# A change to a kernel

A Trainium2 kernel in Tile. Each change is traced through the code before it is run; then its result is given, and at the end why.

## The inputs

From the reference program:

~~~python
kernel_name = 'mk_conv_preact_d4_conv_nchw128_4a3cc7'
~~~

The reference program's inputs, by name, type and shape:

~~~text
x: float32 [8, 128, 64, 64]
L0_conv_conv_w: float32 [64, 64, 3, 3]
L0_conv_conv_b: float32 [64]
L0_conv_expand_w: float32 [64, 128]
L0_conv_concat_w: float32 [128, 64]
L0_conv_concat_b: float32 [64]
L0_conv_ln_g: float32 [64]
L0_conv_ln_b: float32 [64]
L0_conv_in_w: float32 [64, 256]
L0_conv_in_b: float32 [256]
L0_conv_conv1d_w: float32 [3, 128]
L0_conv_conv1d_b: float32 [128]
L0_conv_xproj_w: float32 [128, 36]
L0_conv_dt_w: float32 [4, 128]
L0_conv_dt_b: float32 [128]
L0_conv_A_log: float32 [128, 16]
L0_conv_D_ssm: float32 [128]
L0_conv_out_w: float32 [128, 64]
L0_conv_out_b: float32 [64]
L1_conv_w_down: float32 [128, 128, 9]
L1_conv_w_up: float32 [128, 128, 9]
L1_conv_w_right: float32 [128, 128, 9]
L1_conv_w_left: float32 [128, 128, 9]
L2_conv_w1: float32 [128, 128, 5, 1]
L2_conv_w3: float32 [128, 1, 3, 1]
L2_conv_w4: float32 [128, 3, 1, 8]
L3_conv_offset_w: float32 [27, 128, 3, 3]
L3_conv_offset_b: float32 [27]
L3_conv_dcn_w: float32 [128, 128, 3, 3]
L3_conv_dcn_b: float32 [128]
L3_conv_gamma: float32 [128]
L3_conv_beta: float32 [128]
~~~

## The kernel

This version passes the check below. Parts that the changes do not touch are left out, as marked.

~~~python
from contextlib import ExitStack
import numpy as np
import concourse.bass as bass
import concourse.tile as tile
from concourse import mybir
from concourse._compat import with_exitstack
from concourse.masks import make_identity
F32 = mybir.dt.float32
I32 = mybir.dt.int32
AF = mybir.ActivationFunctionType
ALU = mybir.AluOpType
PSUM = bass.MemoryType.PSUM
DRAM = bass.MemoryType.DRAM
P = 128
B, C, H, W = 8, 128, 64, 64
HW = H * W
NB2 = B // 2
GC, D, DI, N, R, KC = 64, 64, 128, 16, 4, 3
T = 512
TR = T // W
NCH = HW // T
KK = 9
SIDE = H + 3
NT = HW // P
@with_exitstack
def conv_preact_kernel(ctx: ExitStack, tc: tile.TileContext, a: dict, out: bass.AP):
    nc = tc.nc
# ... lines 28 to 34 stand in the diff
    make_identity(nc, ident)
    gmat = const.tile([P, P], F32, name="gmat")
    nc.gpsimd.memset(gmat, 0.25)
    gview = gmat.rearrange("p (g q) -> p g q", q=4)
    nc.gpsimd.affine_select(
        out=gview, in_=gview, pattern=[[-4, 32], [0, 4]], compare_op=ALU.is_ge,
        fill=0.0, base=0, channel_multiplier=1,
    )
    nc.gpsimd.affine_select(
        out=gview, in_=gview, pattern=[[4, 32], [0, 4]], compare_op=ALU.is_ge,
        fill=0.0, base=3, channel_multiplier=-1,
# ... lines 46 to 54 stand in the diff
    def group_stats(src, psum, tag):
        st = small.tile([P, 8, 6], F32, name="gn_st")
        for i in range(8):
            nc.vector.bn_stats(st[:, i, :], src[:, i * 512 : (i + 1) * 512])
        mv = small.tile([P, 2], F32, name="gn_mv")
        nc.vector.bn_aggr(mv, st.rearrange("p a s -> p (a s)"))
        ps = psum.tile([P, 512], F32, tag=tag, name="gn_ps")
        nc.tensor.matmul(ps[:, 0:1], lhsT=gmat, rhs=mv[:, 0:1], start=True, stop=True)
        gm = small.tile([P, 1], F32, name="gn_mean")
        nc.vector.tensor_copy(gm, ps[:, 0:1])
        dm = small.tile([P, 1], F32, name="gn_dm")
        nc.vector.tensor_sub(dm, mv[:, 0:1], gm)
        vv = small.tile([P, 1], F32, name="gn_vv")
        nc.vector.scalar_tensor_tensor(vv, dm, dm, mv[:, 1:2], ALU.mult, ALU.add)
        nc.tensor.matmul(ps[:, 1:2], lhsT=gmat, rhs=vv, start=True, stop=True)
        sd = small.tile([P, 1], F32, name="gn_sd")
        nc.scalar.activation(sd, ps[:, 1:2], AF.Sqrt, bias=eps)
        rs = small.tile([P, 1], F32, name="gn_rs")
        nc.vector.reciprocal(rs, sd)
# ... lines 74 to 249 stand in the diff
    with ExitStack() as ctx:
        wp = ctx.enter_context(tc.tile_pool(name="l1w", bufs=1))
        pp = ctx.enter_context(tc.tile_pool(name="l1ps", bufs=2, space=PSUM))
        for name in ("w_down", "w_up", "w_right", "w_left"):
            w = wp.tile([P, K, P], F32, name=name)
            nc.sync.dma_start(w, a[name])
            if name in ("w_down", "w_up"):
                views = [v.rearrange("p b (h w) -> p b h w", w=W) for v in X]
            else:
                views = [v.rearrange("p b (h w) -> p b w h", w=W) for v in X]
            reverse = name in ("w_up", "w_left")
            for s in range(1, H):
                cur = H - 1 - s if reverse else s
                prev = cur + 1 if reverse else cur - 1
                for i, v in enumerate(views):
                    ps = pp.tile([P, NB2, W], F32, tag=f"ps{i}", name=f"ps{i}")
                    for k in [PAD] + [k for k in range(K) if k != PAD]:
                        c0, c1 = max(0, PAD - k), min(W, W + PAD - k)
                        nc.tensor.matmul(
                            ps[:, :, c0:c1],
                            lhsT=w[:, k, :],
                            rhs=v[:, :, prev, c0 + k - PAD : c1 + k - PAD],
                            start=(k == PAD),
                            stop=(k == K - 1),
                        )
                    nc.vector.scalar_tensor_tensor(
                        v[:, :, cur, :], ps, 0.0, v[:, :, cur, :], ALU.max, ALU.add
                    )
def layer2_and_samples(tc, a, ident, slot, x1d, x3d, tables, group_stats, rows):
    nc = tc.nc
    with ExitStack() as ctx:
        wp = ctx.enter_context(tc.tile_pool(name="l2w", bufs=1))
        w2 = ctx.enter_context(tc.tile_pool(name="l2", bufs=2))
        pp = ctx.enter_context(tc.tile_pool(name="l2ps", bufs=4, space=PSUM))
        po = ctx.enter_context(tc.tile_pool(name="l2om", bufs=1, space=PSUM))
        w1 = wp.tile([P, 5, P], F32, name="w1")
        nc.sync.dma_start(w1, a["w1"])
        w3 = wp.tile([P, 3], F32, name="w3")
        nc.sync.dma_start(w3, a["w3"])
        w4s = wp.tile([P, 3, 8], F32, name="w4s")
        nc.sync.dma_start(w4s, a["w4"])
        w4 = wp.tile([P, 3, P], F32, name="w4")
        for k in range(3):
            nc.vector.tensor_copy(
                w4[:, k, :].rearrange("p (i g) -> p i g", g=8),
                w4s[:, k, :].unsqueeze(1).to_broadcast([P, 16, 8]),
            )
        offw = wp.tile([P, KK, 3 * KK], F32, name="offw")
        nc.sync.dma_start(offw, a["offset_w"])
        offb = wp.tile([3 * KK, 1], F32, name="offb")
        nc.sync.dma_start(offb, a["offset_b"])
        base_i = wp.tile([P, NT, 3, 3, 2], I32, name="base_i")
        for half in range(2):
            sl = slice(half * 64, half * 64 + 64)
            nc.gpsimd.iota(
                base_i[sl, :, :, :, 0], pattern=[[2, NT], [1, 3], [0, 3]],
                base=half - 1, channel_multiplier=0,
            )
            nc.gpsimd.iota(
                base_i[sl, :, :, :, 1], pattern=[[0, NT], [0, 3], [1, 3]],
                base=-1, channel_multiplier=1,
            )
        base = wp.tile([P, NT, 2 * KK], F32, name="base")
        nc.vector.tensor_copy(base, base_i.rearrange("p t i j c -> p t (i j c)"))
        zero = wp.tile([SIDE, 2, C], F32, name="zero")
        nc.gpsimd.memset(zero, 0.0)
        for b in range(B):
            tab = tables[b].rearrange("(y x) (q c) -> x y q c", x=SIDE, c=C)
            for q in range(4):
                gone = []
                for d in (q // 2, q % 2):
                    gone.append([(0, 2 - d), (2 - d + H, SIDE)])
                for y0, y1 in gone[0]:
                    nc.sync.dma_start(tab[:, y0:y1, q, :], zero[:, 0 : y1 - y0, :])
                yv = slice(2 - q // 2, 2 - q // 2 + H)
                for x0, x1 in gone[1]:
                    nc.sync.dma_start(
                        tab[x0:x1, yv, q, :].rearrange("x y c -> y x c"),
                        zero[0:H, 0 : x1 - x0, :],
                    )
        t1 = wp.tile([P, H + 2, W], F32, name="t1")
        nc.gpsimd.memset(t1, 0.0)
        for b in range(B):
            xb = slot(b)
            x3b = rows(xb)
            for q in range(NCH):
                s = slice(q * T, q * T + T)
                x1 = w2.tile([P, T], F32, name="x1")
                nc.sync.dma_start(x1, x1d[b][:, s])
                nc.gpsimd.tensor_add(xb[:, s], xb[:, s], x1)
            gm, rs = group_stats(xb, pp, "ps")
            xf = w2.tile([P, HW], F32, tag="xn", name="xn2", bufs=1)
            nc.vector.tensor_scalar(xf, xb, gm, rs, ALU.subtract, ALU.mult)
            xn = rows(xf)
            for g in range(NCH):
                r0 = g * TR
                ps = pp.tile([P, TR, W], F32, tag="ps", name="ps_t1")
                for k in (2, 0, 1, 3, 4):
                    o0, o1 = max(0, 2 - k - r0), min(TR, H + 2 - k - r0)
# ... lines 349 to 357 left out
            for g in range(NCH):
                r0 = g * TR
# ... lines 360 to 366 left out
                ps = pp.tile([P, TR, W], F32, tag="ps", name="ps_t4")
                for k in (1, 0, 2):
                    dx = 2 * (k - 1)
                    c0, c1 = max(0, -dx), min(W, W - dx)
# ... lines 371 to 378 left out
                xg = x3b[:, r0 : r0 + TR, :]
                nc.gpsimd.tensor_add(xg, xg, t3)
            nc.sync.dma_start(x3d[b], xb)
            gm, rs = group_stats(xb, pp, "ps")
            xf = w2.tile([P, HW], F32, tag="xn", name="xn3", bufs=1)
            nc.vector.tensor_scalar(xf, xb, gm, rs, ALU.subtract, ALU.mult)
            xn = rows(xf)
            tab = tables[b].rearrange("(y x) (q c) -> x y q c", x=SIDE, c=C)
            for t0 in range(0, NT, 4):
                ps = pp.tile([P, 4, P], F32, tag="ps", name="ps_tok")
# ... lines 389 to 393 left out
                for q in range(4):
                    dy, dx = q // 2, q % 2
# ... lines 396 to 403 left out
            for g in range(NCH):
                r0 = g * TR
                ps = pp.tile([P, TR, W], F32, tag="ps", name="ps_off")[0 : 3 * KK]
                for k in [4] + [k for k in range(KK) if k != 4]:
                    dy, dx = k // 3 - 1, k % 3 - 1
                    o0, o1 = max(0, -(r0 + dy)), min(TR, H - r0 - dy)
                    c0, c1 = max(0, -dx), min(W, W - dx)
# ... lines 411 to 450 left out
            mask = w2.tile([P, NT, KK], F32, name="mask", bufs=1)
# ... lines 452 to 462 left out
def layer3(tc, a, ident, eps, slot, x3d, tables, y_out):
    nc = tc.nc
    PAIR = 2
    G3, WT = 3, 8
    with ExitStack() as ctx:
        wp = ctx.enter_context(tc.tile_pool(name="l3w", bufs=1))
# ... lines 469 to 474 left out
        st = wp.tile([P, B * NCH, 6], F32, name="bn_st")
        with tc.tile_pool(name="l3m", bufs=1) as mp, tc.tile_pool(name="l3", bufs=2) as w2, tc.tile_pool(
            name="l3ps", bufs=2, space=PSUM
        ) as pp, tc.tile_pool(name="l3pr", bufs=1, space=PSUM) as pr_pool:
# ... lines 479 to 488 left out
            def sample(b, t, k0, wps, samp, col):
                idx, _ = views[b]
                got = w2.tile([P, G3, 4, C], F32, name="got", bufs=7)
                for k in range(G3):
                    nc.gpsimd.indirect_dma_start(
# ... lines 494 to 496 left out
                        in_offset=bass.IndirectOffsetOnAxis(ap=idx[:, t, k0 + k : k0 + k + 1], axis=0),
                    )
                prod = pr_pool.tile([P, 2, T], F32, name="prod")
                prod = prod[:, :, 0 : G3 * C].rearrange("p q (k c) -> p k q c", c=C)
                def weights(q0):
                    w = wps[:, t % WT, k0 : k0 + G3, q0 : q0 + 2]
                    return w.unsqueeze(3).to_broadcast([P, G3, 2, C])
# ... lines 504 to 507 left out
                ps = pp.tile([P, G3, P], F32, name="ps_s")
                for k in range(G3):
                    for q in range(2):
                        nc.tensor.matmul(
                            ps[:, k, :], lhsT=got[:, k, q, :], rhs=ident, start=(q == 0), stop=(q == 1)
                        )
                nc.scalar.copy(samp[:, k0 : k0 + G3, col : col + P], ps)
            def convolve(b, t0, samp):
                ps = pp.tile([P, PAIR * P], F32, name="ps_o")
                for k in range(KK):
                    nc.tensor.matmul(
                        ps, lhsT=dcn_w[:, k, :], rhs=samp[:, k, :], start=(k == 0), stop=(k == KK - 1)
                    )
                nc.scalar.activation(
                    slot(b)[:, t0 * P : (t0 + PAIR) * P], ps, AF.Identity, bias=dcn_b
                )
            with tc.manual_schedule():
# ... lines 525 to 527 left out
                for b in range(B):
                    _, wgt = views[b]
                    for t0 in range(0, NT, PAIR):
                        if t0 == NT // 2 and b + 1 < B:
                            begin(b + 1)
                        if t0 % WT == 0:
                            wps = pp.tile([P, WT, KK, 4], F32, name="wps")
                            nc.scalar.copy(wps, wgt[:, t0 : t0 + WT, :, :])
                        samp = w2.tile([P, KK, PAIR * P], F32, name="samp")
                        for j in range(PAIR):
                            for k0 in range(0, KK, G3):
                                sample(b, t0 + j, k0, wps, samp, j * P)
                                for work in later.pop(step, ()):
                                    work()
                                step += 1
                        later.setdefault(step + 1, []).append(
                            lambda b=b, t0=t0, samp=samp: convolve(b, t0, samp)
                        )
                        if (t0 + PAIR) * P % T == 0:
                            g = (t0 + PAIR) * P // T - 1
                            later.setdefault(step + 4, []).append(
                                lambda b=b, g=g: nc.vector.bn_stats(
                                    st[:, b * NCH + g, :], slot(b)[:, g * T : (g + 1) * T]
# ... lines 551 to 555 left out
        mv = wp.tile([P, 2], F32, name="bn_mv")
        nc.vector.bn_aggr(mv, st.rearrange("p a s -> p (a s)"))
        sc = wp.tile([P, 1], F32, name="bn_sc")
        nc.scalar.activation(sc, mv[:, 1:2], AF.Sqrt, bias=eps)
        nc.vector.reciprocal(sc, sc)
        nc.vector.tensor_mul(sc, sc, gamma)
        with tc.tile_pool(name="l3e", bufs=4) as ep:
            E = 2 * T
            for b in range(B):
                for g in range(HW // E):
                    s = slice(g * E, (g + 1) * E)
                    x3 = ep.tile([P, E], F32, name="x3")
                    nc.sync.dma_start(x3, x3d[b][:, s])
                    v = slot(b)[:, s]
                    nc.vector.tensor_scalar(v, v, mv[:, 0:1], sc, ALU.subtract, ALU.mult)
                    nc.scalar.activation(v, v, AF.Identity, bias=beta)
                    nc.vector.scalar_tensor_tensor(v, v, 0.1, v, ALU.mult, ALU.max)
                    nc.gpsimd.tensor_add(x3, x3, v)
                    nc.scalar.dma_start(y_out[b][:, s], x3)
def layouts(i):
    col = lambda v: v.reshape(-1, 1)
    return {
# ... lines 578 to 593 stand in the diff
        "D_ssm": col(i["L0_conv_D_ssm"]),
        "out_w": i["L0_conv_out_w"],
        "out_b": col(i["L0_conv_out_b"]),
        "w_down": i["L1_conv_w_down"].transpose(1, 2, 0),
        "w_up": i["L1_conv_w_up"].transpose(1, 2, 0),
        "w_right": i["L1_conv_w_right"].transpose(1, 2, 0),
        "w_left": i["L1_conv_w_left"].transpose(1, 2, 0),
        "w1": i["L2_conv_w1"].reshape(C, C, 5).transpose(1, 2, 0),
        "w3": i["L2_conv_w3"].reshape(C, 3),
        "w4": i["L2_conv_w4"].reshape(C, 3, 8),
        "offset_w": i["L3_conv_offset_w"].reshape(3 * KK, C, KK).transpose(1, 2, 0),
        "offset_b": col(i["L3_conv_offset_b"]),
        "dcn_w": i["L3_conv_dcn_w"].reshape(C, C, KK).transpose(1, 2, 0),
        "dcn_b": col(i["L3_conv_dcn_b"]),
        "gamma": col(i["L3_conv_gamma"]),
        "beta": col(i["L3_conv_beta"]),
    }
def kernel(**inputs):
    import concourse.bacc as _bacc
    from concourse.bass_utils import run_bass_kernel_spmd as _run
    nc = _bacc.Bacc("TRN2", target_bir_lowering=False, num_devices=1)
    arrays, args = {}, {}
    for name, v in layouts({k: np.asarray(v) for k, v in inputs.items()}).items():
        v = np.ascontiguousarray(v)
        arrays[f"in_{name}"] = v
        args[name] = nc.dram_tensor(f"in_{name}", v.shape, mybir.dt.from_np(v.dtype), kind="ExternalInput").ap()
    out = nc.dram_tensor("out", (B, C, H, W), F32, kind="ExternalOutput").ap()
# ... lines 621 to 623 left out
~~~

## The check

Each version is built for the chip and then run in the instruction-level simulator with its race detector on. The run must end, and the outputs must be finite and agree with the reference within bounds. A version can fail by a data race, a semaphore race, a deadlock, NaN or inf, wrong values, a read of memory that it has not written, or a refusal by the build. The simulator fills memory that was never written with NaN and refuses most reads of bytes that still belong to an earlier tile. Tile gives a tile its slot at its first write; tiles of one tag take their slots in the order in which the code first writes them, while other ready work may be reordered; a deadlock over slots is found when the kernel is built.

## Change 1, to the kernel above

~~~diff
--- before.py
+++ after.py
@@ -28,7 +28,6 @@
     x_in = a["x"].rearrange("b c h w -> b c (h w)")
     y_out = out.rearrange("b c h w -> b c (h w)")
     const = ctx.enter_context(tc.tile_pool(name="const", bufs=1))
-    big = ctx.enter_context(tc.tile_pool(name="big", bufs=1))
     small = ctx.enter_context(tc.tile_pool(name="small", bufs=2))
     dram = ctx.enter_context(tc.tile_pool(name="dram", bufs=1, space=DRAM))
     ident = const.tile([P, P], F32, name="ident")
@@ -46,9 +45,6 @@
     )
     eps = const.tile([P, 1], F32, name="eps")
     nc.gpsimd.memset(eps, 1e-5)
-    X = [big.tile([P, NB2, HW], F32, name=f"X{i}") for i in range(2)]
-    def slot(b):
-        return X[b // NB2][:, b % NB2, :]
     x1d = [dram.tile([C, HW], F32, name=f"x1d{b}") for b in range(B)]
     x3d = [dram.tile([C, HW], F32, name=f"x3d{b}") for b in range(B)]
     tables = [dram.tile([SIDE * SIDE, 4 * C], F32, name=f"table{b}") for b in range(B)]
@@ -74,176 +70,438 @@
         return gm, rs
     def rows(ap):
         return ap.rearrange("p (r w) -> p r w", w=W)
+    norm1 = const.tile([P, B, 2], F32, name="norm1")
+    layer0(tc, a, ident, gmat, x_in, x1d, norm1)
+    big = ctx.enter_context(tc.tile_pool(name="big", bufs=1))
+    X = [big.tile([P, NB2, HW], F32, name=f"X{i}") for i in range(2)]
+    def slot(b):
+        return X[b // NB2][:, b % NB2, :]
     for b in range(B):
-        nc.sync.dma_start(slot(b), x_in[b])
-    layer0(tc, a, slot, x1d, group_stats, rows)
+        nc.sync.dma_start(slot(b), x1d[b])
+        nc.vector.tensor_scalar(
+            slot(b), slot(b), norm1[:, b, 0:1], norm1[:, b, 1:2], ALU.subtract, ALU.mult
+        )
     layer1(tc, a, X)
     layer2_and_samples(tc, a, ident, slot, x1d, x3d, tables, group_stats, rows)
     layer3(tc, a, ident, eps, slot, x3d, tables, y_out)
-def layer0(tc, a, slot, x1d, group_stats, rows):
+def layer0(tc, a, ident, gmat, x_in, x1d, norm1):
     nc = tc.nc
+    CH = 2 * T
+    CR = CH // W
+    NCK = HW // CH
     with ExitStack() as ctx:
         wp = ctx.enter_context(tc.tile_pool(name="l0w", bufs=1))
         w2 = ctx.enter_context(tc.tile_pool(name="l0", bufs=2))
-        pb = ctx.enter_context(tc.tile_pool(name="l0bc", bufs=4, space=PSUM))
-        pm = ctx.enter_context(tc.tile_pool(name="l0ps", bufs=4, space=PSUM))
-        def load(name, shape, src):
+        pbc = ctx.enter_context(tc.tile_pool(name="l0bc", bufs=2, space=PSUM))
+        py = ctx.enter_context(tc.tile_pool(name="l0y", bufs=1, space=PSUM))
+        pcv = ctx.enter_context(tc.tile_pool(name="l0cv", bufs=2, space=PSUM))
+        pg = ctx.enter_context(tc.tile_pool(name="l0g", bufs=1, space=PSUM))
+        def load(name, shape, *parts):
             t = wp.tile(shape, F32, name=name)
-            nc.sync.dma_start(t, src)
+            for sl, src in parts:
+                nc.sync.dma_start(t[sl], src)
             return t
-        expand_w = load("expand_w", [D, 2 * D], a["expand_w"])
-        concat_w = load("concat_w", [2 * D, D], a["concat_w"])
-        in_w = load("in_w", [D, 2 * DI], a["in_w"])
-        xproj_w = load("xproj_w", [DI, R + 2 * N], a["xproj_w"])
-        dt_w = load("dt_w", [R, DI], a["dt_w"])
-        concat_b = load("concat_b", [D, 1], a["concat_b"])
-        ln_g = load("ln_g", [D, 1], a["ln_g"])
-        ln_b = load("ln_b", [D, 1], a["ln_b"])
-        in_b = load("in_b", [DI, 2], a["in_b"])
-        c1_w = load("c1_w", [DI, KC], a["conv1d_w"])
-        c1_b = load("c1_b", [DI, 1], a["conv1d_b"])
-        dt_b = load("dt_b", [DI, 1], a["dt_b"])
-        d_ssm = load("d_ssm", [DI, 1], a["D_ssm"])
-        a_neg = load("a_neg", [DI, N], a["A_log"])
-        nc.scalar.activation(a_neg, a_neg, AF.Exp)
-        nc.vector.tensor_scalar_mul(a_neg, a_neg, -1.0)
-        eps64 = wp.tile([D, 1], F32, name="eps64")
-        nc.gpsimd.memset(eps64, 1e-5)
-        conv = wp.tile([P, 9, P], F32, name="conv")
-        nc.gpsimd.memset(conv, 0.0)
-        nc.sync.dma_start(conv[GC:P, :, GC:P], a["conv_w"])
-        out_w = wp.tile([DI, P], F32, name="out_w")
-        nc.gpsimd.memset(out_w, 0.0)
-        nc.sync.dma_start(out_w[:, 0:D], a["out_w"])
-        eye = wp.tile([D, P], F32, name="eye")
-        nc.gpsimd.memset(eye, 1.0)
-        nc.gpsimd.affine_select(
-            out=eye, in_=eye, pattern=[[-1, P]], compare_op=ALU.is_equal,
-            fill=0.0, base=0, channel_multiplier=1,
-        )
-        bias = wp.tile([P, 1], F32, name="bias")
-        nc.sync.dma_start(bias[0:D, :], a["out_b"])
-        nc.sync.dma_start(bias[GC:P, :], a["conv_b"])
-        avg = wp.tile([D, D], F32, name="avg")
-        nc.gpsimd.memset(avg, 1.0 / D)
-        def product(lhsT, rhs, m=P):
-            ps = pm.tile([P, T], F32, tag="ps", name="ps")
-            nc.tensor.matmul(ps[0:m, :], lhsT=lhsT, rhs=rhs, start=True, stop=True)
-            return ps[0:m, :]
-        for b in range(B):
-            xb = slot(b)
-            gm, rs = group_stats(xb, pm, "ps")
-            xn_old = xs_old = carry_old = None
-            for g in range(NCH):
-                r0 = g * TR
-                xn = w2.tile([P, TR + 2, W], F32, name="xn")
-                if g:
-                    nc.gpsimd.tensor_copy(xn[:, 0, :], xn_old[:, TR, :])
-                n_rows = TR + (g < NCH - 1)
-                nc.vector.tensor_scalar(
-                    xn[:, 1 : 1 + n_rows, :], rows(xb)[:, r0 : r0 + n_rows, :], gm, rs,
-                    ALU.subtract, ALU.mult,
+        ALL, LO, HI = slice(0, P), slice(0, 64), slice(64, P)
+        both = lambda src: ((LO, src), (HI, src))
+        expand_t = load("expand_t", [P, D], (ALL, a["expand_t"]))
+        concat_w = load("concat_w", [P, D], (ALL, a["concat_w"]))
+        in_w = load("in_w", [P, 2 * DI], *both(a["in_w"]))
+        xproj_w = load("xproj_w", [DI, R + 2 * N], (ALL, a["xproj_w"]))
+        xdt_t = load("xdt_t", [R, DI], (slice(0, R), a["xdt_t"]))
+        dt_w = load("dt_w", [R, DI], (slice(0, R), a["dt_w"]))
+        concat_b = load("concat_b", [P, 1], *both(a["concat_b"]))
+        ln_g = load("ln_g", [P, 1], *both(a["ln_g"]))
+        ln_b = load("ln_b", [P, 1], *both(a["ln_b"]))
+        in_b = load("in_b", [DI, 2], (ALL, a["in_b"]))
+        c1_w = load("c1_w", [DI, KC], (ALL, a["conv1d_w"]))
+        c1_rows = load("c1_rows", [P, KC * DI], (ALL, a["conv1d_rows"].to_broadcast([P, KC * DI])))
+        c1_b = load("c1_b", [DI, 1], (ALL, a["conv1d_b"]))
+        dt_b = load("dt_b", [DI, 1], (ALL, a["dt_b"]))
+        d_ssm = load("d_ssm", [DI, 1], (ALL, a["D_ssm"]))
+        a_neg = load("a_neg", [DI, N], (ALL, a["A_log"]))
+        conv = load("conv", [P, 9, GC], (HI, a["conv_w"]))
+        out_w = load("out_w", [DI, D], (ALL, a["out_w"]))
+        out_b = load("out_b", [P, 1], *both(a["out_b"]))
+        bias = [
+            load("bias0", [P, 1], (HI, a["conv_b"])),
+            load("bias1", [P, 1], (LO, a["conv_b"])),
+        ]
+        with tc.manual_schedule():
+            nc.scalar.preload_act_table_set("natural_log_exp_and_others")
+            nc.vector.tensor_add(bias[0][LO], out_b[LO], concat_b[LO])
+            nc.vector.tensor_add(bias[1][HI], out_b[HI], concat_b[HI])
+            eps = wp.tile([P, 1], F32, name="eps0")
+            nc.gpsimd.memset(eps, 1e-5)
+            def ps_g(name):
+                return pg.tile([P, T], F32, tag="g", name=name)
+            avg = wp.tile([P, P], F32, name="avg")
+            nc.gpsimd.memset(avg, 0.0)
+            nc.gpsimd.memset(avg[LO, 0:D], 1.0 / D)
+            nc.gpsimd.memset(avg[HI, D:P], 1.0 / D)
+            ps = ps_g("ps_ec")
+            nc.tensor.matmul(ps[LO, 0:D], lhsT=expand_t, rhs=concat_w, start=True, stop=True)
+            ec = wp.tile([D, D], F32, name="ec")
+            nc.vector.tensor_copy(ec, ps[LO, 0:D])
+            row = wp.tile([D, 1], F32, name="row")
+            nc.vector.reduce_sum(row, ec, axis=mybir.AxisListType.X)
+            nc.vector.tensor_scalar_mul(row, row, -1.0 / D)
+            ecc = wp.tile([D, D], F32, name="ecc")
+            nc.vector.tensor_scalar_add(ecc, ec, row)
+            ps = ps_g("ps_cb")
+            nc.tensor.matmul(ps[:, 0:1], lhsT=avg, rhs=concat_b, start=True, stop=True)
+            cbc = wp.tile([P, 1], F32, name="cbc")
+            nc.vector.tensor_sub(cbc, concat_b, ps[:, 0:1])
+            ps = ps_g("ps_ib")
+            for i in range(2):
+                nc.tensor.matmul(
+                    ps[:, i : i + 1], lhsT=in_w[LO, i * DI : (i + 1) * DI], rhs=ln_b[LO], start=True, stop=True
                 )
-                mid = xn[:, 1 : 1 + TR, :].rearrange("p r w -> p (r w)")
-                ex = w2.tile([2 * D, T], F32, tag="tmp", name="ex", bufs=6)
-                nc.scalar.copy(ex, product(expand_w, mid[0:GC, :]))
-                t = w2.tile([D, T], F32, name="t")
-                nc.scalar.activation(t, product(concat_w, ex, D), AF.Identity, bias=concat_b)
-                tcen = w2.tile([D, T], F32, tag="tmp", name="tcen", bufs=6)
-                nc.vector.tensor_sub(tcen, t, product(avg, t, D))
-                sq = w2.tile([D, T], F32, tag="tmp", name="sq", bufs=6)
-                nc.gpsimd.tensor_mul(sq, tcen, tcen)
-                sd = w2.tile([D, T], F32, tag="tmp", name="sd", bufs=6)
-                nc.scalar.activation(sd, product(avg, sq, D), AF.Sqrt, bias=eps64)
-                nc.vector.reciprocal(sd, sd)
-                tn = w2.tile([D, T], F32, tag="tmp", name="tn", bufs=6)
-                nc.gpsimd.tensor_mul(tn, tcen, sd)
-                nc.gpsimd.tensor_scalar(tn, tn, ln_g, ln_b, ALU.mult, ALU.add)
-                xs = w2.tile([DI, KC - 1 + T], F32, name="xs")
-                if g:
-                    nc.gpsimd.tensor_copy(xs[:, 0 : KC - 1], xs_old[:, T : T + KC - 1])
-                else:
-                    nc.gpsimd.memset(xs[:, 0 : KC - 1], 0.0)
-                nc.scalar.activation(
-                    xs[:, KC - 1 :], product(in_w[:, 0:DI], tn), AF.Identity, bias=in_b[:, 0:1]
+            nc.vector.tensor_add(in_b, in_b, ps[:, 0:2])
+            nc.vector.tensor_scalar_mul(in_w, in_w, ln_g)
+            w_k = wp.tile([P, KC, DI], F32, name="w_k")
+            nc.vector.tensor_mul(
+                w_k, c1_rows.rearrange("p (k i) -> p k i", i=DI), in_w[:, 0:DI].unsqueeze(1).to_broadcast([P, KC, DI])
+            )
+            b_xc = wp.tile([DI, KC], F32, name="b_xc")
+            nc.vector.tensor_copy(b_xc[:, 0:1], c1_w[:, 2:3])
+            for i in (1, 2):
+                nc.vector.tensor_add(b_xc[:, i : i + 1], b_xc[:, i - 1 : i], c1_w[:, 2 - i : 3 - i])
+            nc.vector.tensor_scalar(b_xc, b_xc, in_b[:, 0:1], c1_b, ALU.mult, ALU.add)
+            ps = ps_g("ps_dt")
+            nc.tensor.matmul(ps[:, 0:DI], lhsT=xdt_t, rhs=dt_w, start=True, stop=True)
+            w_dt = wp.tile([DI, DI], F32, name="w_dt")
+            nc.vector.tensor_copy(w_dt, ps[:, 0:DI])
+            w_bc = wp.tile([DI, 2, 8, N], F32, name="w_bc")
+            for i in range(2):
+                nc.vector.tensor_copy(
+                    w_bc[:, i], xproj_w[:, R + i * N : R + (i + 1) * N].unsqueeze(1).to_broadcast([DI, 8, N])
                 )
-                zs = w2.tile([DI, T], F32, name="zs")
-                nc.scalar.activation(zs, product(in_w[:, DI:], tn), AF.Silu, bias=in_b[:, 1:2])
-                xc = w2.tile([DI, T], F32, name="xc")
-                acc = w2.tile([DI, T], F32, tag="tmp", name="acc", bufs=6)
-                nc.vector.tensor_scalar(
-                    acc, xs[:, 0:T], c1_w[:, 0:1], c1_b, ALU.mult, ALU.add
+            nc.scalar.activation(a_neg, a_neg, AF.Exp)
+            nc.vector.tensor_scalar_mul(a_neg, a_neg, -1.0)
+            quad = wp.tile([P, 32], F32, name="quad")
+            nc.vector.tensor_copy(quad, ident[:, 0:32])
+            for j in range(1, 4):
+                nc.vector.tensor_add(quad, quad, ident[:, 32 * j : 32 * j + 32])
+            m_u = wp.tile([P, 4, 8, N], F32, name="m_u")
+            nc.vector.tensor_copy(
+                m_u, quad.rearrange("p (r d) -> p r d", d=8).unsqueeze(3).to_broadcast([P, 4, 8, N])
+            )
+            m_dt = wp.tile([P, 4, 8, N], F32, name="m_dt")
+            nc.vector.tensor_mul(
+                m_dt, m_u, a_neg.unsqueeze(1).unsqueeze(1).to_broadcast([P, 4, 8, N])
+            )
+            m_y = wp.tile([P, 4, 32], F32, name="m_y")
+            nc.gpsimd.memset(m_y, 1.0)
+            nc.gpsimd.affine_select(
+                out=m_y, in_=m_y, pattern=[[128, 4], [-16, 32]], compare_op=ALU.is_ge,
+                fill=0.0, base=0, channel_multiplier=1,
+            )
+            nc.gpsimd.affine_select(
+                out=m_y, in_=m_y, pattern=[[-128, 4], [16, 32]], compare_op=ALU.is_ge,
+                fill=0.0, base=15, channel_multiplier=-1,
+            )
+            def norms(mv, gm, rs, name):
+                ps = ps_g("ps_gn")
+                nc.tensor.matmul(ps[:, 0:1], lhsT=gmat, rhs=mv[:, 0:1], start=True, stop=True)
+                nc.vector.tensor_copy(gm, ps[:, 0:1])
+                dm = w2.tile([P, 2], F32, name=f"{name}_dm")
+                nc.vector.tensor_sub(dm[:, 0:1], mv[:, 0:1], gm)
+                nc.vector.scalar_tensor_tensor(
+                    dm[:, 1:2], dm[:, 0:1], dm[:, 0:1], mv[:, 1:2], ALU.mult, ALU.add
                 )
-                for k in range(1, KC):
-                    nc.vector.scalar_tensor_tensor(
-                        acc, xs[:, k : k + T], c1_w[:, k : k + 1], acc, ALU.mult, ALU.add
-                    )
-                nc.scalar.activation(xc, acc, AF.Silu)
-                dtr = w2.tile([R, T], F32, name="dtr")
-                nc.scalar.copy(dtr, product(xproj_w[:, 0:R], xc, R))
-                pv = product(dt_w, dtr)
-                e = w2.tile([DI, T], F32, tag="tmp", name="e", bufs=6)
-                nc.scalar.activation(e, pv, AF.Abs, bias=dt_b)
-                nc.scalar.activation(e, e, AF.Exp, scale=-1.0)
-                dt = w2.tile([DI, T], F32, name="dt")
-                nc.vector.tensor_scalar(dt, pv, dt_b, 0.0, ALU.add, ALU.max)
-                lost = w2.tile([DI, T], F32, tag="tmp", name="lost", bufs=6)
-                nc.vector.tensor_scalar(lost, e, 1.0, 1.0, ALU.add, ALU.subtract)
-                nc.gpsimd.tensor_sub(lost, e, lost)
-                nc.scalar.activation(e, e, AF.Ln, bias=1.0)
-                nc.gpsimd.tensor_add(e, e, lost)
-                nc.gpsimd.tensor_add(dt, dt, e)
-                u = w2.tile([DI, T], F32, name="u")
-                nc.gpsimd.tensor_mul(u, dt, xc)
-                y = w2.tile([DI, T], F32, name="y")
-                carry = w2.tile([DI, N], F32, name="carry")
-                for n in range(N):
-                    col_b, col_c = (
-                        xproj_w[:, i : i + 1].to_broadcast([DI, DI]) for i in (R + n, R + N + n)
-                    )
-                    da = w2.tile([DI, T], F32, name="da", bufs=3)
-                    nc.scalar.activation(da, dt, AF.Exp, scale=a_neg[:, n : n + 1])
-                    bn = pb.tile([DI, T], F32, tag="bc", name="bn")
-                    nc.tensor.matmul(bn, lhsT=col_b, rhs=xc, start=True, stop=True)
-                    cn = pb.tile([DI, T], F32, tag="bc", name="cn")
-                    nc.tensor.matmul(cn, lhsT=col_c, rhs=xc, start=True, stop=True)
-                    h = w2.tile([DI, T], F32, name="h", bufs=4)
-                    nc.vector.tensor_mul(h, u, bn)
+                ps = ps_g("ps_gv")
+                nc.tensor.matmul(ps[:, 0:1], lhsT=gmat, rhs=dm[:, 1:2], start=True, stop=True)
+                nc.scalar.activation(dm[:, 0:1], ps[:, 0:1], AF.Ln, bias=eps)
+                nc.scalar.activation(rs, dm[:, 0:1], AF.Exp, scale=-0.5)
+            total = B * NCK
+            norm0 = {}
+            S = {}
+            events = {}
+            def at(when, what):
+                events.setdefault(when, []).append(what)
+            def plan_stats(b, t0):
+                st = w2.tile([P, 8, 6], F32, name="st0")
+                def part(i):
+                    xs = w2.tile([P, T], F32, name="x_st")
+                    nc.sync.dma_start(xs, x_in[b][:, i * T : (i + 1) * T])
+                    at_next = lambda: nc.vector.bn_stats(st[:, i, :], xs)
+                    return at_next
+                def done():
+                    mv = w2.tile([P, 2], F32, name="mv0")
+                    nc.vector.bn_aggr(mv, st.rearrange("p a s -> p (a s)"))
+                    gm = w2.tile([P, 1], F32, name="gm0")
+                    rs = w2.tile([P, 1], F32, name="rs0")
+                    norms(mv, gm, rs, "n0")
+                    norm0[b] = gm, rs
+                for i in range(8):
+                    box = {}
+                    at(t0 + 2 * i, lambda i=i, box=box: box.update(f=part(i)))
+                    at(t0 + 2 * i + 3, lambda box=box: box["f"]())
+                at(t0 + 19, done)
+            def plan_chunk(c):
+                b, g = c // NCK, c % NCK
+                r0 = g * CR
+                t0 = 16 * c
+                s = S[c] = {}
+                lo, hi = max(0, r0 - 1), min(H, r0 + CR + 1)
+                first = lo - (r0 - 1)
+                n_rows = hi - lo
+                def load_x():
+                    s["xr"] = w2.tile([P, CR + 2, W], F32, name="xr", bufs=4)
+                    nc.sync.dma_start(
+                        s["xr"][:, first : first + n_rows, :], x_in[b].rearrange("p (r w) -> p r w", w=W)[:, lo:hi, :]
+                    )
+                def normalize():
+                    gm, rs = norm0[b]
+                    s["xn"] = w2.tile([P, CR + 2, W], F32, name="xn", bufs=4)
+                    sl = slice(first, first + n_rows)
+                    nc.vector.tensor_scalar(s["xn"][:, sl, :], s["xr"][:, sl, :], gm, rs, ALU.subtract, ALU.mult)
+                def half_x(h, rows=LO):
+                    return s["xn"][rows, 1 + 8 * h : 9 + 8 * h, :].rearrange("p r w -> p (r w)")
+                def t_product():
+                    s["ps_t"] = ps_g("ps_t")
+                    for h, sl in enumerate((LO, HI)):
+                        nc.tensor.matmul(s["ps_t"][sl, :], lhsT=ecc, rhs=half_x(h), start=True, stop=True)
+                def t_square():
+                    s["tc"] = w2.tile([P, T], F32, name="tcen")
+                    s["sq"] = w2.tile([P, T], F32, name="sq")
+                    nc.scalar.activation(s["sq"], s["ps_t"], AF.Square, bias=cbc)
+                    nc.scalar.activation(s["tc"], s["ps_t"], AF.Identity, bias=cbc)
+                def t_var():
+                    s["ps_v"] = ps_g("ps_var")
+                    nc.tensor.matmul(s["ps_v"], lhsT=avg, rhs=s["sq"], start=True, stop=True)
+                def t_rs():
+                    nc.scalar.activation(s["sq"], s["ps_v"], AF.Ln, bias=eps)
+                    nc.scalar.activation(s["sq"], s["sq"], AF.Exp, scale=-0.5)
+                def t_norm():
+                    q = s["q"] = w2.tile([P, KC - 1 + T], F32, name="q")
+                    if g == 0:
+                        nc.gpsimd.memset(q[LO, 0 : KC - 1], 0.0)
+                    nc.gpsimd.tensor_mul(q[:, KC - 1 :], s["tc"], s["sq"])
+                def t_edge():
+                    q = s["q"]
+                    if g:
+                        nc.scalar.copy(q[LO, 0 : KC - 1], S[c - 1]["q"][HI, T:])
+                    nc.scalar.copy(q[HI, 0 : KC - 1], q[LO, T:])
+                def xs_product():
+                    q = s["q"]
+                    s["ps_x"] = [pcv.tile([P, T], F32, tag="cv", name="ps_x") for _ in range(2)]
+                    for k in range(KC):
+                        for h, sl in enumerate((LO, HI)):
+                            nc.tensor.matmul(
+                                s["ps_x"][h], lhsT=w_k[sl, k, :], rhs=q[sl, k : k + T],
+                                start=(k == 0), stop=(k == KC - 1),
+                            )
+                def z_product():
+                    q = s["q"]
+                    s["ps_z"] = [pcv.tile([P, T], F32, tag="cv", name="ps_z") for _ in range(2)]
+                    for h, sl in enumerate((LO, HI)):
+                        nc.tensor.matmul(
+                            s["ps_z"][h], lhsT=in_w[sl, DI:], rhs=q[sl, KC - 1 :], start=True, stop=True
+                        )
+                def xs_silu():
+                    xc = s["xc"] = w2.tile([DI, 2, T], F32, name="xc", bufs=3)
+                    for h in range(2):
+                        ps = s["ps_x"][h]
+                        edge = KC - 1 if g == 0 and h == 0 else 0
+                        nc.scalar.activation(xc[:, h, edge:], ps[:, edge:], AF.Silu, bias=b_xc[:, 2:3])
+                        for i in range(edge):
+                            nc.scalar.activation(
+                                xc[:, h, i : i + 1], ps[:, i : i + 1], AF.Silu, bias=b_xc[:, i : i + 1]
+                            )
+                def z_silu():
+                    zs = s["zs"] = w2.tile([DI, 2, T], F32, name="zs", bufs=3)
+                    for h in range(2):
+                        nc.scalar.activation(zs[:, h], s["ps_z"][h], AF.Silu, bias=in_b[:, 1:2])
+                    nc.scalar.preload_act_table_set("natural_log_exp_and_others")
+                def v_product(h):
+                    s["ps_dt"] = ps_g("ps_v")
+                    nc.tensor.matmul(s["ps_dt"], lhsT=w_dt, rhs=s["xc"][:, h], start=True, stop=True)
+                def v_exp(h):
+                    e = s["e", h] = w2.tile([DI, T], F32, name="e")
+                    rv = s["rv", h] = w2.tile([DI, T], F32, name="rv")
+                    ln = s["ln", h] = w2.tile([DI, T], F32, name="ln")
+                    nc.scalar.activation(e, s["ps_dt"], AF.Abs, bias=dt_b)
+                    nc.scalar.activation(rv, s["ps_dt"], AF.Relu, bias=dt_b)
+                    nc.scalar.activation(e, e, AF.Exp, scale=-1.0)
+                    nc.scalar.activation(ln, e, AF.Ln, bias=1.0)
+                def v_round(h):
+                    w = s["w", h] = w2.tile([DI, T], F32, name="w")
+                    nc.vector.tensor_scalar(w, s["e", h], 1.0, 1.0, ALU.add, ALU.subtract)
+                def v_sum(h):
+                    if h == 0:
+                        s["dt"] = w2.tile([DI, 2, T], F32, name="dt")
+                        s["u"] = w2.tile([DI, 2, T], F32, name="u")
+                    e, w = s["e", h], s["w", h]
+                    nc.gpsimd.tensor_sub(w, e, w)
+                    nc.gpsimd.tensor_add(w, w, s["ln", h])
+                    nc.gpsimd.tensor_add(s["dt"][:, h], w, s["rv", h])
+                    nc.gpsimd.tensor_mul(s["u"][:, h], s["dt"][:, h], s["xc"][:, h])
+                def bc_product(i, h):
+                    s["ps_bc"] = ps_g("ps_bc")
+                    nc.tensor.matmul(
+                        s["ps_bc"], lhsT=w_bc[:, i].rearrange("p d n -> p (d n)"), rhs=s["xc"][:, h],
+                        start=True, stop=True,
+                    )
+                def bc_copy(i, h):
+                    if i == 0:
+                        s["bc", h] = w2.tile([P, 2, T], F32, name="bc")
+                    nc.scalar.copy(s["bc", h][:, i], s["ps_bc"])
+                def y_gate(h):
+                    y = s["y", h] = w2.tile([DI, T], F32, name="y", bufs=3)
+                    nc.vector.scalar_tensor_tensor(y, s["xc"][:, h], d_ssm, s["ps_y", h], ALU.mult, ALU.add)
+                def y_mul(h):
+                    y = s["y", h]
+                    nc.gpsimd.tensor_mul(y, y, s["zs"][:, h])
+                taps = [4] + [k for k in range(9) if k != 4]
+                def conv_taps(ks):
+                    if 4 in ks:
+                        s["ps_c"] = [pcv.tile([P, T], F32, tag="cv", name="ps_c") for _ in range(2)]
+                        for h, sl in enumerate((LO, HI)):
+                            nc.tensor.matmul(s["ps_c"][h][sl], lhsT=ec, rhs=half_x(h), start=True, stop=False)
+                    for k in ks:
+                        dy, dx = k // 3 - 1, k % 3 - 1
+                        for h, sl in enumerate((HI, LO)):
+                            q0 = r0 + 8 * h
+                            o0, o1 = max(0, -(q0 + dy)), min(TR, H - q0 - dy)
+                            c0, c1 = max(0, -dx), min(W, W - dx)
+                            nc.tensor.matmul(
+                                s["ps_c"][h].rearrange("p (r w) -> p r w", w=W)[sl, o0:o1, c0:c1],
+                                lhsT=conv[HI, k, :],
+                                rhs=s["xn"][HI, 1 + 8 * h + o0 + dy : 1 + 8 * h + o1 + dy, c0 + dx : c1 + dx],
+                                start=(k == 4), stop=(k == taps[-1]),
+                            )
+                def y_product():
+                    for h, sl in enumerate((LO, HI)):
+                        nc.tensor.matmul(s["ps_c"][h][sl], lhsT=out_w, rhs=s["y", h], start=False, stop=True)
+                def out_relu():
+                    res = s["res"] = w2.tile([P, 2, T], F32, name="res")
+                    ps = s["ps_c"]
+                    nc.scalar.activation(res[:, 0], ps[0], AF.Relu, bias=bias[0])
+                    nc.scalar.activation(res[HI, 1], ps[1][LO], AF.Relu, bias=bias[1][LO])
+                    nc.scalar.activation(res[LO, 1], ps[1][HI], AF.Relu, bias=bias[1][HI])
+                def out_add():
+                    res = s["res"]
+                    xr = s["xr"][:, 1 : 1 + CR, :].rearrange("p r w -> p (r w)")
+                    res = res.rearrange("p h t -> p (h t)")
+                    nc.gpsimd.tensor_add(res, res, xr)
+                    nc.sync.dma_start(x1d[b][:, g * CH : (g + 1) * CH], res)
+                def out_stats():
+                    if g == 0:
+                        s["st"] = w2.tile([P, 8, 6], F32, name="st1")
+                    else:
+                        s["st"] = S[c - 1]["st"]
+                    for h in range(2):
+                        nc.vector.bn_stats(s["st"][:, 2 * g + h, :], s["res"][:, h])
+                    if g == NCK - 1:
+                        mv = w2.tile([P, 2], F32, name="mv1")
+                        nc.vector.bn_aggr(mv, s["st"].rearrange("p a s -> p (a s)"))
+                        norms(mv, norm1[:, b, 0:1], norm1[:, b, 1:2], "n1")
+                at(t0 - 33, load_x)
+                at(t0 - 29, normalize)
+                at(t0 - 26, t_product)
+                at(t0 - 25, t_square)
+                at(t0 - 24, t_var)
+                at(t0 - 23, t_rs)
+                at(t0 - 22, t_norm)
+                at(t0 - 20, t_edge)
+                at(t0 - 15, xs_product)
+                at(t0 - 14, xs_silu)
+                at(t0 - 14, z_product)
+                at(t0 - 14, z_silu)
+                for h in range(2):
+                    at(t0 - 12 + h, lambda h=h: v_product(h))
+                    at(t0 - 11 + h, lambda h=h: v_exp(h))
+                    at(t0 - 10 + h, lambda h=h: v_round(h))
+                    at(t0 - 9 + 2 * h, lambda h=h: v_sum(h))
+                for i, h in ((0, 0), (1, 0), (0, 1), (1, 1)):
+                    when = t0 - 5 + 2 * h + i
+                    at(when, lambda i=i, h=h: bc_product(i, h))
+                    at(when + 1, lambda i=i, h=h: bc_copy(i, h))
+                for h in range(2):
+                    at(t0 + 8 * h + 10, lambda h=h: y_gate(h))
+                    at(t0 + 8 * h + 11, lambda h=h: y_mul(h))
+                for i, ks in enumerate((taps[0:1], taps[1:3], taps[3:5], taps[5:7], taps[7:9])):
+                    at(t0 + 22 + i, lambda ks=ks: conv_taps(ks))
+                at(t0 + 26, y_product)
+                at(t0 + 27, out_relu)
+                at(t0 + 28, out_add)
+                at(t0 + 33, out_stats)
+            def where(i):
+                return i // 16, i // 8 % 2, i // 2 % 4, 2 * (i % 2)
+            steps = {}
+            def spread(i, mask, src):
+                c, h, r, j0 = where(i)
+                for j in (0, 1):
+                    q = slice(32 * (j0 + j), 32 * (j0 + j) + 32)
+                    nc.tensor.matmul(
+                        steps[i]["bc"][:, j, :],
+                        lhsT=mask[q, r].rearrange("p d n -> p (d n)"),
+                        rhs=S[c][src][q, h, :],
+                        start=True, stop=True,
+                    )
+            def step_decay(i):
+                steps[i] = {"bc": pbc.tile([P, 2, T], F32, name="bc_ps")}
+                spread(i, m_dt, "dt")
+                da = steps[i]["da"] = w2.tile([P, 2, T], F32, name="da")
+                nc.scalar.activation(da, steps[i]["bc"], AF.Exp)
+            def step_scan(i):
+                c, h, r, j0 = where(i)
+                s, st = S[c], steps[i]
+                if r == 0 and j0 == 0:
+                    s["carry", h] = w2.tile([P, 4, 4], F32, name="carry")
+                nc.vector.tensor_mul(
+                    st["bc"], st["bc"], s["bc", h][:, 0].unsqueeze(1).to_broadcast([P, 2, T])
+                )
+                hb = st["hb"] = w2.tile([P, 2, T], F32, name="hb", bufs=5)
+                for j in (0, 1):
+                    if h:
+                        start = s["carry", 0][:, r, j0 + j : j0 + j + 1]
+                    elif c % NCK:
+                        start = S[c - 1]["carry", 1][:, r, j0 + j : j0 + j + 1]
+                    else:
+                        start = 0.0
                     nc.vector.tensor_tensor_scan(
-                        h, da, h, carry_old[:, n : n + 1] if g else 0.0, ALU.mult, ALU.add
-                    )
-                    nc.gpsimd.tensor_copy(carry[:, n : n + 1], h[:, T - 1 : T])
-                    if n:
-                        nc.vector.tensor_mul(h, h, cn)
-                        nc.gpsimd.tensor_add(y, y, h)
-                    else:
-                        nc.vector.tensor_mul(y, h, cn)
-                nc.vector.scalar_tensor_tensor(y, xc, d_ssm, y, ALU.mult, ALU.add)
-                nc.gpsimd.tensor_mul(y, y, zs)
-                ps = pm.tile([P, T], F32, tag="ps", name="ps_out")
-                ps3 = rows(ps)
-                taps = [4] + [k for k in range(9) if k != 4]
-                for k in taps:
-                    dy, dx = k // 3 - 1, k % 3 - 1
-                    o0, o1 = max(0, -(r0 + dy)), min(TR, H - r0 - dy)
-                    c0, c1 = max(0, -dx), min(W, W - dx)
+                        hb[:, j, :], st["da"][:, j, :], st["bc"][:, j, :], start, ALU.mult, ALU.add
+                    )
+            def step_carry(i):
+                c, h, r, j0 = where(i)
+                nc.scalar.copy(S[c]["carry", h][:, r, j0 : j0 + 2], steps[i]["hb"][:, :, T - 1])
+            def step_weigh(i):
+                c, h, r, j0 = where(i)
+                hb = steps[i]["hb"]
+                nc.gpsimd.tensor_mul(hb, hb, S[c]["bc", h][:, 1].unsqueeze(1).to_broadcast([P, 2, T]))
+            def round_sum(i):
+                c, h, r, _ = where(i)
+                if r == 0:
+                    S[c]["ps_y", h] = py.tile([DI, T], F32, name="ps_y")
+                for j in range(4):
                     nc.tensor.matmul(
-                        ps3[:, o0:o1, c0:c1],
-                        lhsT=conv[:, k, :],
-                        rhs=xn[:, 1 + o0 + dy : 1 + o1 + dy, c0 + dx : c1 + dx],
-                        start=(k == 4),
-                        stop=False,
-                    )
-                nc.tensor.matmul(ps, lhsT=eye, rhs=t, start=False, stop=False)
-                nc.tensor.matmul(ps, lhsT=out_w, rhs=y, start=False, stop=True)
-                res = w2.tile([P, T], F32, name="res")
-                nc.scalar.activation(res, ps, AF.Relu, bias=bias)
-                xg = xb[:, g * T : (g + 1) * T]
-                nc.gpsimd.tensor_add(xg, xg, res)
-                xn_old, xs_old, carry_old = xn, xs, carry
-            nc.sync.dma_start(x1d[b], xb)
-            gm, rs = group_stats(xb, pm, "ps")
-            nc.vector.tensor_scalar(xb, xb, gm, rs, ALU.subtract, ALU.mult)
+                        S[c]["ps_y", h][32 * j : 32 * j + 32, :],
+                        lhsT=m_y[:, r, :],
+                        rhs=steps[i + j // 2]["hb"][:, j % 2, :],
+                        start=(r == 0), stop=(r == 3),
+                    )
+            n_steps = 16 * total
+            for c in range(total):
+                plan_chunk(c)
+                if c % NCK == 0:
+                    plan_stats(c // NCK, 16 * c - 57)
+            for i in range(min(events), n_steps + 40):
+                if 0 <= i + 1 < n_steps:
+                    step_decay(i + 1)
+                if 0 <= i - 1 < n_steps:
+                    step_carry(i - 1)
+                if 0 <= i + 1 < n_steps:
+                    spread(i + 1, m_u, "u")
+                if 0 <= i < n_steps:
+                    step_scan(i)
+                if 0 <= i - 1 < n_steps:
+                    step_weigh(i - 1)
+                for what in events.pop(i, ()):
+                    what()
+                if i % 2 and 0 <= i - 3 < n_steps:
+                    round_sum(i - 3)
 def layer1(tc, a, X):
     nc = tc.nc
     K, PAD = 9, 4
@@ -578,16 +836,18 @@
         "x": i["x"],
         "conv_w": i["L0_conv_conv_w"].transpose(1, 2, 3, 0).reshape(GC, 9, GC),
         "conv_b": col(i["L0_conv_conv_b"]),
-        "expand_w": i["L0_conv_expand_w"],
+        "expand_t": i["L0_conv_expand_w"].transpose(1, 0),
         "concat_w": i["L0_conv_concat_w"],
         "concat_b": col(i["L0_conv_concat_b"]),
         "ln_g": col(i["L0_conv_ln_g"]),
         "ln_b": col(i["L0_conv_ln_b"]),
         "in_w": i["L0_conv_in_w"],
         "in_b": i["L0_conv_in_b"].reshape(2, DI).transpose(1, 0),
+        "conv1d_rows": i["L0_conv_conv1d_w"].reshape(1, -1),
         "conv1d_w": i["L0_conv_conv1d_w"].transpose(1, 0),
         "conv1d_b": col(i["L0_conv_conv1d_b"]),
         "xproj_w": i["L0_conv_xproj_w"],
+        "xdt_t": i["L0_conv_xproj_w"][:, 0:R].transpose(1, 0),
         "dt_w": i["L0_conv_dt_w"],
         "dt_b": col(i["L0_conv_dt_b"]),
         "A_log": i["L0_conv_A_log"],
~~~

### Trace

1. Hunks in order.
- Hunks 1-2: pool `big` and `X` are created after layer0.
- Hunk 3: new `norm1` [128,8,2]. `X` is loaded from `x1d` and normalised. layer0 is rewritten in chunks of CH=1024 (CR=16, NCK=4, total=32, 512 steps) under `manual_schedule`. New PSUM pools: `l0bc` bufs 2, `l0y` bufs 1, `l0cv` bufs 2, `l0g` bufs 1. Folded weights `ec`, `ecc`, `w_k`, `w_dt`, `w_bc`, masks `m_u`, `m_dt`, `m_y`, and an event table.
- Hunk 4: layouts `expand_t`, `conv1d_rows`, `xdt_t`.

2. PSUM banks: `bc_ps` [128,2,512] is 2 banks × 2 = 4, `ps_y` 1, tag "cv" 2, tag "g" 1. That is 8 of 8 and fits.

3. SBUF per partition, pool `l0`, in KiB: xr 4.5×4=18, xn 18, x_st 4, tcen 4, sq 4, q about 4.1, xc 12, zs 12, e/rv/ln/w 16, dt 8, u 8, bc 8, y 6, res 8, da 8, hb 20. The sum is about 158. `l0w` adds w_k 1.5, c1_rows 1.5, conv 2.25, m_u 2, m_dt 2, in_w 1, w_bc 1 and small tiles, about 16. The total near 176 is well under about 208, since the 128 KiB of `X` comes later.

4. Tag "g", one slot, times modulo 16 with t0 ≡ 0: ps_t is written at 6 and read at 7, ps_var 8/9. For ps_v, h0 is written at 4 and read at 5, h1 written at 5 and read at 6. At 5 `v_exp(0)` was appended before `v_product(1)`, so the shared key `s["ps_dt"]` is read before it is rebound. At 6, `v_exp(1)` of chunk c−1 was appended before `t_product` of chunk c, because plans run in ascending c. ps_bc is written at 11-14, each copy appended before the next product. `norms` closes its own tiles, at 1 (`t0+33`) and 10 (−57+19). No two "g" tiles are live together.

5. Tag "cv", two slots: ps_x is written at 1 and read at 2. ps_z is written and read at 2, after `xs_silu`. ps_c opens at t0+22 (6) and `out_relu` releases it at 11. No overlap.

6. SBUF slots. `bc`, bufs 2: (c,0) is first written at t0−4 and last read by `step_weigh(t0+7)` at trip t0+8; (c+1,0) arrives at t0+12. (c,1) is last read by `step_weigh(t0+15)` at t0+16, but (c+1,1) is first written by `bc_copy(0,1)` at t0+16−2 = t0+14. Two slots then hold (c,1) and (c+1,0), and (c+1,1) needs a third. Does it wait on instructions later in ScalarE's queue? Slot (c,1) is released by `step_weigh(t0+15)`. In trip t0+16, `step_carry(t0+15)` reads `hb` on ScalarE before `step_weigh` overwrites `hb` in place on GpSimd. So the release depends on a ScalarE copy written two trips after `bc_copy`.

7. Counting allocations for step 6, first chunks, t0=0: (0,0) first written at −4 takes slot A, (0,1) at −2 takes B. (1,0) at 12 takes A, free since 8. (1,1) at 14 needs a slot: A is held until trip 24, B until trip 16. `nc.scalar.copy(s["bc", h][:, i], s["ps_bc"])` at trip 14 must wait for B. B's readers still to come are:
- `step_scan(15)`, whose `tensor_mul` reads `s["bc",1][:,0]` at trip 15.
- `step_weigh(14)` at trip 15.
- `step_weigh(15)` at trip 16.

`step_weigh(14)` overwrites `hb` of step 14, which `step_carry(14)` reads on ScalarE at trip 15, after the blocked copy in written order. The Trainium skill's page "PSUM — Partial Sum Buffer" states that the ScalarE queue is strict FIFO. The cycle is `bc_copy` (trip 14) → release of B → `step_weigh(14)` → `step_carry(14)` → `bc_copy`, provided the written order is the queue order. Layer 3 staggers its work by hand under the same `manual_schedule`, which points to written order being kept; the implementation is left out. If ScalarE work may overtake, `step_carry` needs no `bc` slot, `bc_product(1,1)` only waits on "g", and the cycle opens.

8. Would overtaking survive other tags? `da` and `bc_ps` for step 15 were written at trip 14 before the events. Those for step 16 at trip 15 wait on step 14 only. `carry` (1,0) first written at trip 17 takes the slot of (0,0), last read at trip 15. Nothing here depends on the blocked copy, so reordering would resolve the wait. The deadlock therefore rests on fixed order.

9. Other tags under fixed order. `dt`/`u`, bufs 2: chunk c is written at t0−9 and last read at t0+14, and c+2 arrives at t0+23. `xc`, bufs 3: live −14 to +18, needed again at +34. `zs` is live to +19. `xr`, bufs 4: −33 to +28, reused at +31. `xn`: −29 to +26, reused at +35. `q`: −22 to −4 (`t_edge` of c+1), reused at +10. `x_st`: written at 2i and read at 2i+3, reused at 2i+4. `ps_y` (c,0): `round_sum(t0+6)` runs at t0+9, `y_gate(0)` at t0+10, and the next tile opens at t0+11. Only `bc` is short; all others were sized exactly.

10. Row tiles and banks. `spread` writes row tiles j0 and j0+1 into `bc[:, j, :]`, separate banks. `xs_product` uses LO and HI rows into separate tiles. In `conv_taps`, `ec` runs on rows LO into `ps_c[0][LO]` and conv on rows HI into `ps_c[0][HI]`: one bank, different quadrants, so neither `start=True` clears the other's bits. The skill page reports the collision for one bank × quadrant, while quoting a stricter per-bank rule; a race report here is possible but would come in the run.

11. Unwritten reads. For g=0 `xr` row 0 is not loaded and tap clipping `o0 = max(0, -(q0+dy))` skips it. For g=3 row 17 is skipped by `o1`. `bias[0]` has HI loaded and LO added, and `bias[1]` the reverse. `norm0[0]` is set at −38, before `normalize` at −29. The last event, 496+33=529, lies below 552.

12. Operand legality. `res[HI,1]` from `ps[1][LO]` and the `t_edge` copies shift partitions by 64 on ScalarE; the Trainium skill does not say whether the build refuses this. The scan takes one PSUM input, and the two-SBUF-input VectorE operations start on equal partitions.

13. Weighing. The shortage on tag `bc` at trip 14 is certain by count, and it becomes a cycle through ScalarE's queue if `manual_schedule` keeps written order. A slot deadlock is found at build time, ahead of the possible bank race of step 10 or any numerical fault. A refusal from step 12 is only possible. The forecast is a deadlock at build.

Verdict before the run: it deadlocks (chance of passing: 14 in 100).

### Result

The version deadlocked.

~~~text
DeadlockException: Deadlock detected!
Tile x_st_756 (needed by I-757, InstDMACopy from kernel.py::226) is waiting for a slot of tag 'x_st' (without tag= or offset=, a tile's tag is its name) of pool 'l0' (bufs=2); all of that tag's slots are held by x_st_674, x_st_714.
Tile bc_693 (needed by I-694, InstTensorCopy from kernel.py::349) is waiting for a slot of tag 'bc' (without tag= or offset=, a tile's tag is its name) of pool 'l0' (bufs=2); all of that tag's slots are held by bc_368, bc_651.
Tile ps_bc_695 (needed by I-696, InstMatmult from kernel.py::342) is waiting for a slot of tag 'g' of pool 'l0g' (bufs=1); all of that tag's slots are held by ps_bc_672.
If the tiles on a line above must be live at the same time, raise bufs= for their tag or give some of them another tag.
  line 881, in kernel: with tile.TileContext(nc) as tc:
~~~

## Trying a fix

Steps 6 and 7 found this: bc_693 is chunk (1,1), bc_651 is (1,0) and bc_368 is (0,1). ps_bc_695 and x_st_756 are queued behind the same cycle. Three halves are live at trip 14, so tag `bc` needs a third slot.

~~~diff
--- before.py
+++ after.py
@@ -346,5 +346,5 @@
                 def bc_copy(i, h):
                     if i == 0:
-                        s["bc", h] = w2.tile([P, 2, T], F32, name="bc")
+                        s["bc", h] = w2.tile([P, 2, T], F32, name="bc", bufs=3)
                     nc.scalar.copy(s["bc", h][:, i], s["ps_bc"])
                 def y_gate(h):
~~~

With three slots, (1,1) takes the slot of (0,0), last read at trip 8, and (2,0) at trip 28 takes that of (0,1), free since 16. The slot adds 4 KiB, near 180 of 208. Recounting `hb`, `carry`, `y`, `q`, `x_st`, "g" and "cv" shows no other shortage. The risks left are faults the build stop hid: two row tiles writing different quadrants of `ps_c`, and numerical bounds. Chance of passing: 77 in 100.

The patched version passed the check.

The run confirms that one more `bc` slot removes the deadlock, and that neither the row tiles in `ps_c` nor the bounds fail the check; the patched version was not run on a chip. The patch cures the fault for the check and keeps the staggered schedule and its overlap. It gives up 4 KiB per partition. First writing (1,1) at trip 16, after `step_weigh(15)`, could be another cure, but it would shift other events and is untried.

## Why change 1 failed

The rule: tiles live together need a slot each (the message), and ScalarE's queue is strict FIFO (the Trainium skill, "PSUM — Partial Sum Buffer"). That `manual_schedule` keeps written order is inferred from the result. Before the change, layer0 had no `manual_schedule`, and each `bn` and `cn` was a PSUM tile used within its own pass over `n`, so no SBUF copy of `bn` or `cn` had to live across chunks.

On a chip. The build stops while the instructions are being ordered, so no program exists and nothing reaches a chip.

The trace in hindsight. Steps 6 and 7 decided it: the third `bc` tile at trip 14 and the cycle through `step_carry`. A clause of step 9 is false: it says that all other tags were sized exactly, but `hb` has `bufs=5` with at most four tiles live, since the tile of an even step i is written at trip i and last read by `round_sum(i)` at trip i+3.

Step 7 rested on a guess, marked as such, that `manual_schedule` keeps written order; the deadlock supports it. Step 8's claim that reordering would open the cycle is not run. Step 9 did not count `hb`, `y` or `res`; the pass with a change to `bc` alone shows that they suffice.

The doubts of steps 10 and 12, row tiles sharing a `ps_c` bank and partition-shifted ScalarE operands, stand unchanged in the patched version. The build accepts them and the race detector is silent; neither is proof for a chip.

To carry over. In a hand-staggered pipeline under `manual_schedule`, list for each tag the trip of first write and last read of every tile, and compare the largest overlap with `bufs`. Where one call site allocates two tiles per chunk, count both, and check whether the release depends on work queued behind the waiting write on the same engine.
